# Transformer block: layer norms, 16-head attention and routed experts

A Trainium2 kernel in raw Bass, and a series of changes to it. Each change is traced through the code, then its result is given.

The kernel runs one transformer block over 16 batches of 256 tokens, with a separate instruction stream for the Sync, GpSimd, Scalar, Vector and Tensor engines. The first phase goes batch by batch: tokens are normalised, queries and keys are split into three bf16 parts and packed through DRAM scratch, row maxima are folded into the scores, and the attention output is projected into `ybig`. The second phase goes over eight tiles of 512 tokens: `residual1`, routing, the routed and shared experts, `residual2`, and a store from `ot[par]`. Loops are Python ranges, most with the first and last passes peeled, and two-deep or four-deep buffers are chosen by `par` or a ring slot. All order between engines, and many orders within one engine, come from semaphores whose wait targets are absolute counts, most of them computed from the batch, unit or tile number.

## The inputs

The reference program's inputs, by name, type and shape:

~~~text
L0_attn_x: float32 [16, 256, 128]
L0_attn_w_q: float32 [128, 128]
L0_attn_b_q: float32 [128]
L0_attn_w_k: float32 [128, 128]
L0_attn_b_k: float32 [128]
L0_attn_w_v: float32 [128, 128]
L0_attn_b_v: float32 [128]
L0_attn_w_o: float32 [128, 128]
L0_attn_b_o: float32 [128]
L0_ffn_gate_w: float32 [32, 128]
L0_ffn_e_bias: float32 [32]
L0_ffn_up_w: float32 [32, 64, 128]
L0_ffn_down_w: float32 [32, 128, 64]
L0_ffn_shared_up_w: float32 [256, 128]
L0_ffn_shared_down_w: float32 [128, 256]
~~~

## The kernel

This version passes the check below. Parts that the changes do not touch are left out, as marked.

~~~python
from contextlib import ExitStack
import numpy as np
import concourse.bass as bass
from concourse import mybir
F32 = mybir.dt.float32
BF16 = mybir.dt.bfloat16
I32 = mybir.dt.int32
ALU = mybir.AluOpType
ACT = mybir.ActivationFunctionType
AX = mybir.AxisListType
P = 128
NB, T, D = 16, 256, 128
H, DK = 16, 8
TH = T // P
NT = NB * TH
NBLK = H // 2
UB = NBLK // 2
NU = 2 * NB
SLOTS = 6
Q_PARTS = (0, 0, 0, 1, 1, 2)
K_PARTS = (0, 1, 2, 0, 1, 0)
QK_ROWS = SLOTS * DK
M_ROWS = 3
HR = 64
RING = 4
SCALE = float(DK) ** -0.5
VC = 32
E, EI, GROUPS, TOPG, TOPK = 32, 64, 8, 4, 6
ROUTED_SCALE = 2.5
SI = 256
TILE = 512
NTILE = NB * T // TILE
C4 = TILE // P
RBLK = E * EI // P
FBLK = RBLK + SI // P
HRING = 3
LAG = 2
EPS = 1e-5
RSQRT_MAGIC = 0x5F3759DF
LN_LINKS = 16
RT_LINKS = 38
class Link:
    def __init__(self, eng, sem, base):
        self.eng, self.sem, self.base, self.n = eng, sem, base, 0
    def __call__(self, instruction):
        self.n += 1
        instruction.then_inc(self.sem, 1)
        self.eng.wait_ge(self.sem, self.base + self.n)
def block_kernel(nc, x, wq, wk, wv, wo, bq, bk, bv, bo, gate, ebias, up, shup, down, shdown,
                 ident_f, ident_b, sel, out):
    with ExitStack() as ctx:
        def sb(name, shape, dt=F32):
            return ctx.enter_context(nc.sbuf_tensor(name, shape, dt))
        def ps(name, shape):
            return ctx.enter_context(nc.psum_tensor(name, shape, F32))
        def sem(name):
            return ctx.enter_context(nc.semaphore(name))
        q_scratch = nc.dram_tensor("q_scratch", (NB, SLOTS, 4, DK, UB, T), BF16).ap()
        k_scratch = nc.dram_tensor("k_scratch", (NB, SLOTS, 4, DK, UB, T), BF16).ap()
# ... lines 60 to 83 left out
        kp = [sb(f"kp{i}", [P, UB, T], BF16) for i in range(RING)]
        vv = [sb(f"vv{i}", [P, TH, H, VC]) for i in range(2)]
        mneg = [sb(f"mneg{i}", [P, TH, 2, UB]) for i in range(2)]
        m_rest, m_zero = sb("m_rest", [P, TH, 2, UB]), sb("m_zero", [P, TH, 2, UB])
        m_parts = sb("m_parts", [P, TH, 2, M_ROWS, UB], BF16)
        mT_sb = [sb(f"mT{i}", [2 * M_ROWS * UB, T], BF16) for i in range(2)]
# ... lines 90 to 126 left out
        wb_loaded = sem("wb_loaded")
        preset = sem("preset")
        ln1_done = sem("ln1_done")
        ln1_link = sem("ln1_link")
# ... lines 131 to 185 left out
        N_WA, N_WB = 12, 10
        Y_ALL = NB
        block = ctx.enter_context(nc.Block())
        @block.sync
        def _(sp):
            xd = x.rearrange("(n p) d -> p n d", p=P)
            sp.dma_start(xbig[:, 0:4], xd[:, 0:4]).then_inc(xq_loaded[0], 16)
            sp.dma_start(wq_sb[:, :], wq).then_inc(wa_loaded, 16)
            sp.dma_start(wk_sb[:, :], wk).then_inc(wa_loaded, 16)
            sp.dma_start(idf[:, :], ident_f).then_inc(wa_loaded, 16)
            sp.dma_start(bqk_sb[:, 0:1], bq.unsqueeze(1)).then_inc(wa_loaded, 16)
            sp.dma_start(bqk_sb[:, 1:2], bk.unsqueeze(1)).then_inc(wa_loaded, 16)
            sp.dma_start(wv_sb[:, :], wv).then_inc(wa_loaded, 16)
            for th in range(TH):
                sp.dma_start(bv_sb[:, th], bv.unsqueeze(0).to_broadcast((P, D))).then_inc(wa_loaded, 16)
            sp.dma_start(xbig[:, 4:NT], xd[:, 4:NT]).then_inc(xq_loaded[1], 16)
            sp.dma_start(idb[:, :], ident_b).then_inc(wa_loaded, 16)
            sp.dma_start(wo_sb[:, :], wo).then_inc(wa_loaded, 16)
            for th in range(TH):
                sp.dma_start(bo_sb[:, th], bo.unsqueeze(0).to_broadcast((P, D))).then_inc(wa_loaded, 16)
            def write_parts(b, par):
                sp.wait_ge(part3_done, b + 1)
                for parts, which, scratch in ((q_parts, Q_PARTS, q_scratch), (k_parts, K_PARTS, k_scratch)):
                    s = 0
                    while s < SLOTS:
# ... lines 211 to 215 left out
                        src = (parts[:, which[s]:which[s] + n, :] if n > 1 and step
                               else parts[:, which[s]:which[s] + 1, :].to_broadcast((P, n, T)))
                        sp.dma_start(dst, src).then_inc(scratch_done[par], 16)
                        s += n
            def load_unit(b, half, slot, par, turn):
                sp.wait_ge(scratch_done[par], 6 * 16 * (turn + 1))
                for dst, scratch in ((qp[slot], q_scratch), (kp[slot], k_scratch)):
                    for hh in range(2):
                        sp.dma_start(dst[HR * hh:HR * hh + QK_ROWS, :, :],
                                     scratch[b, :, 2 * half + hh].rearrange("s d j t -> s d (j t)"),
                                     ).then_inc(packed[slot], 16)
            def load_max(u, slot):
                sp.wait_ge(mT_kept, u + 1)
                for hh in range(2):
                    n = M_ROWS * UB
                    sp.dma_start(qp[slot][HR * hh + QK_ROWS:HR * hh + QK_ROWS + M_ROWS, :, :],
                                 mT_sb[slot % 2][n * hh:n * (hh + 1), :]).then_inc(m_packed[slot], 16)
            sp.wait_ge(preset, 1)
            write_parts(0, 0)
            load_unit(0, 0, 0, 0, 0)
# ... lines 236 to 243 left out
            def batch(it, par, proj):
                b = 2 * it + par
                u = 2 * b
                if not (isinstance(it, int) and b == 0):
                    sp.wait_ge(s2_done, UB * u)
                if proj or par == 0:
                    load_unit(b + 1, 1, (2 * par + 3) % RING, 1 - par, it + par)
                load_max(u + 1, (2 * par + 1) % RING)
                if proj:
                    write_parts(b + 2, par)
                    sp.wait_ge(s2_done, UB * (u + 1))
                    load_unit(b + 2, 0, (2 * par + 4) % RING, par, it + 1)
                if proj or par == 0:
                    load_max(u + 2, (2 * par + 2) % RING)
            for par in range(2):
                batch(0, par, True)
            for dst, src in wb:
                sp.dma_start(dst, src).then_inc(wb_loaded, 16)
            for it in range(1, NB // 2 - 1):
                for par in range(2):
                    batch(it, par, True)
            for par in range(2):
                batch(NB // 2 - 1, par, False)
            od = out.rearrange("(n p) d -> n p d", p=P)
            def store(i, par):
                sp.wait_ge(ot_done, i + 1)
                sp.dma_start(od[bass.ds(C4 * i, C4)].rearrange("n p d -> p n d"),
                             ot[par][:, :, :]).then_inc(stored[par], 16)
            for it in range(0, NTILE // 2):
                for par in range(2):
                    store(2 * it + par, par)
            for par in range(2):
                sp.wait_ge(stored[par], 16 * (NTILE // 2))
        @block.gpsimd
        def _(pool):
            nc.gpsimd.memset(m_zero[:, :, :, :], 0.0)
            for i in range(RING):
                nc.gpsimd.memset(kp[i][:, :, :], 1.0)
            for i in range(3):
                nc.gpsimd.memset(tied[i][:, :, :], 0.0)
            for i in range(2):
                nc.gpsimd.memset(vv[i][:, :, :, DK + 1:VC], 0.0)
                ins = nc.gpsimd.memset(vv[i][:, :, :, DK:DK + 1], 1.0)
            ins.then_inc(preset, 1)
            def split_max(u, par):
                pool.wait_ge(max_done, 2 * UB * (u + 1))
                if not (isinstance(u, int) and u == 0):
                    pool.wait_ge(mT_done, u)
                link = Link(pool, mparts_link, 3 * u)
                m = mneg[par]
                zero = m_zero[:, :, :, :]
                link(nc.gpsimd.tensor_tensor(m_parts[:, :, :, 0], m[:, :, :, :], zero, ALU.add))
                link(nc.gpsimd.tensor_tensor(m_rest[:, :, :, :], m[:, :, :, :], m_parts[:, :, :, 0], ALU.subtract))
                link(nc.gpsimd.tensor_tensor(m_parts[:, :, :, 1], m_rest[:, :, :, :], zero, ALU.add))
                nc.gpsimd.tensor_tensor(m_parts[:, :, :, 2], m_rest[:, :, :, :], m_parts[:, :, :, 1],
                                        ALU.subtract).then_inc(mparts_done, 1)
            for u in range(4):
                split_max(u, u % 2)
            for it in range(1, NU // 4):
                for i in range(4):
                    split_max(4 * it + i, i % 2)
            def residual1(i):
                pool.wait_ge(yn_done, i + 1)
                xi = xbig[:, bass.ds(C4 * i, C4), :]
                nc.gpsimd.tensor_tensor(xi, xi, yn[:, :, :], ALU.add).then_inc(x1_done, 1)
            def residual2(i, par, turn):
                pool.wait_ge(fn_done, i + 1)
                if turn is not None:
                    pool.wait_ge(stored[par], 16 * turn)
                nc.gpsimd.tensor_tensor(ot[par][:, :, :], xbig[:, bass.ds(C4 * i, C4), :], fn[:, :, :],
                                        ALU.add).then_inc(ot_done, 1)
            residual1(0)
            residual1(1)
            residual1(2)
            residual2(0, 0, None)
            residual1(3)
            residual2(1, 1, None)
            for it in range(1, NTILE // 2 - 1):
                for par in range(2):
                    residual1(2 * it + par + 2)
                    residual2(2 * it + par, par, it)
            for par in range(2):
                residual2(NTILE - 2 + par, par, NTILE // 2 - 1)
        @block.scalar
        def _(act):
            def normalise(out_, in_, rs, nm):
                return nc.scalar.activation(out_, in_, ACT.Identity, bias=nm, scale=rs)
            def copy(out_, in_):
                return nc.scalar.activation(out_, in_, ACT.Copy)
            def norm_x(b, first):
                act.wait_ge(ln1_done, 1 if first else 2)
                if not (isinstance(b, int) and b == 0):
                    act.wait_ge(xnT_done, b)
                for th in range(TH):
                    t = bass.ds(TH * b + th, 1)
                    ins = normalise(xn[:, th], xbig[:, t, :], rs1[:, t], nm1[:, t])
                ins.then_inc(xn_done, 1)
            def keep_xnT(b, par, first):
                act.wait_ge(xnT_done, b + 1)
                if not first:
                    act.wait_ge(v_done, b - 1)
                copy(xnT[par][:, :], pM[:, 0:T]).then_inc(xnT_kept, 1)
# ... lines 346 to 352 left out
            def part2(b):
                act.wait_ge(rest_done, b + 1)
                copy(q_parts[:, 1], q_rest[:, :])
                copy(k_parts[:, 1], k_rest[:, :]).then_inc(part2_done, 1)
            def keep_mT(u, slot, turn):
                act.wait_ge(mT_done, u + 1)
                if turn is not None:
                    act.wait_ge(m_packed[(slot - 2) % RING], 2 * 16 * turn)
                copy(mT_sb[slot % 2][:, :], pMb[0:2 * M_ROWS * UB, 0:T]).then_inc(mT_kept, 1)
            def exp(b, j, first):
                act.wait_ge(s2_done, NBLK * b + j + 1)
                if not first:
                    act.wait_ge(pv_done, 4 * (b - 1) + j // 2 + 1)
                nc.scalar.activation(probs[j][:, :, :, :], pS2[j % 2][:, :, :, :], ACT.Exp,
                                     scale=SCALE).then_inc(exp_done, 1)
            def keep_oT(b, half, first):
                act.wait_ge(pv_done, 4 * b + 2 * half + 2)
                if not first:
                    act.wait_ge(o_done, TH * b)
                copy(oT_sb[:, 2 * half:2 * half + 2, :], pO[:, :, :]).then_inc(oT_kept, 1)
            def keep_onT(b, first):
                act.wait_ge(onT_done, b + 1)
                if not first:
                    act.wait_ge(y_done, b)
                copy(onT[:, :], pM[:, 0:T]).then_inc(onT_kept, 1)
            act.wait_ge(wa_loaded, 16 * N_WA)
            act.wait_ge(xq_loaded[0], 16)
            for b in range(2):
                norm_x(b, True)
                keep_xnT(b, b, True)
                part1(b, b, 0, b == 0)
                part2(b)
            keep_mT(0, 0, None)
            def batch(it, par, proj):
                b = 2 * it + par
                start = it == 0
                first = start and par == 0
                more = proj or par == 0
                if proj:
                    norm_x(b + 2, False)
                exp(b, 0, first)
                if proj:
                    keep_xnT(b + 2, par, False)
                s1 = (2 * par + 1) % RING
                keep_mT(2 * b + 1, s1, None if first else it + (s1 >= 2))
                exp(b, 1, first)
                if not first:
                    keep_oT(b - 1, 1, start and par == 1)
                exp(b, 2, first)
                if proj:
                    part1(b + 2, par, it + 1, False)
                exp(b, 3, first)
                if proj:
                    part2(b + 2)
                exp(b, 4, first)
                if more:
                    s2 = (2 * par + 2) % RING
                    keep_mT(2 * b + 2, s2, it + 1)
                exp(b, 5, first)
                keep_oT(b, 0, first)
                exp(b, 6, first)
                if not first:
                    keep_onT(b - 1, start and par == 1)
                exp(b, 7, first)
            for par in range(2):
                batch(0, par, True)
            for it in range(1, NB // 2 - 1):
                for par in range(2):
                    batch(it, par, True)
            for par in range(2):
                batch(NB // 2 - 1, par, False)
            keep_oT(NB - 1, 1, False)
            keep_onT(NB - 1, False)
            def norm_y(i, c, first):
                if c == 0:
                    act.wait_ge(ln2_done, i + 1)
                    if not first:
                        act.wait_ge(x1_done, i)
                for cc in (c, c + 1):
                    ins = normalise(yn[:, cc], ybig[:, bass.ds(C4 * i + cc, 1), :], rs2[:, cc:cc + 1], nm2[:, cc:cc + 1])
                if c:
                    ins.then_inc(yn_done, 1)
# ... lines 435 to 443 left out
            def keep_xT(i, par, first):
                act.wait_ge(x2T_done, i + 1)
                if not first:
                    act.wait_ge(up_done, FBLK * (i - 1))
                copy(xT[par][:, :], pM[:, :]).then_inc(xT_kept, 1)
            def exp_logits(i, first):
                act.wait_ge(logit_done, i + 1)
                if not first:
                    act.wait_ge(cparts_done, i)
                nc.scalar.activation(e_sb[:, :, :], pM[:, 0:C4 * E], ACT.Exp, scale=-1.0).then_inc(e_done, 1)
            def keep_cT(i, par, first):
                act.wait_ge(cT_done, i + 1)
                if not first:
                    act.wait_ge(spread_done, RBLK * (i - 1))
                copy(cT[par][:, :], pMb[0:3 * E, 0:TILE]).then_inc(cT_kept, 1)
            def relu_square(i, k, start):
                n = FBLK * i + k
                act.wait_ge(up_done, n + 1)
                nc.scalar.activation(r_sb[k % 2][:, :], pU[k % 2], ACT.Relu).then_inc(relu_done, 1)
                act.wait_ge(relu_done, n + 1)
                if k < RBLK:
                    if not (start and k < 2):
                        act.wait_ge(h_done, RBLK * i + k - 1)
                    dst = r2_sb[k % 2]
                else:
                    act.wait_ge(down_done, n - 2)
                    dst = h_sb[k % HRING]
                nc.scalar.activation(dst[:, :], r_sb[k % 2][:, :], ACT.Square).then_inc(sq_done, 1)
            def keep_fT(i, par, first):
                act.wait_ge(down_done, FBLK * (i + 1))
                if not first:
                    act.wait_ge(f_done, i)
                copy(fT_sb[:, :], pF[par]).then_inc(fT_kept, 1)
            def norm_f(i, c, first):
                if c == 0:
                    act.wait_ge(ln4_done, i + 1)
                    if not first:
                        act.wait_ge(ot_done, i)
                for cc in (c, c + 1):
                    ins = normalise(fn[:, cc], pN[:, D * cc:D * (cc + 1)], rs4[:, cc:cc + 1], nm4[:, cc:cc + 1])
                if c:
                    ins.then_inc(fn_done, 1)
            norm_y(0, 0, True)
            norm_y(0, 2, True)
            norm_x1(0, 0, True)
            norm_x1(0, 2, True)
            keep_xT(0, 0, True)
            exp_logits(0, True)
            keep_cT(0, 0, True)
            def tile(it, par, more):
                i = 2 * it + par
                start = it == 0
                prev = not (start and par == 0)
                for k in range(FBLK):
                    relu_square(i, k, start and par == 0)
                    if k == 2 and prev:
                        keep_fT(i - 1, 1 - par, start)
                    if more:
                        if k in (2, 3):
                            norm_y(i + 1, 2 * (k - 2), False)
                        if k in (7, 8):
                            norm_x1(i + 1, 2 * (k - 7), False)
                        if k == 9:
                            keep_xT(i + 1, 1 - par, start and par == 0)
                        if k == 10:
                            exp_logits(i + 1, False)
                        if k == 16:
                            keep_cT(i + 1, 1 - par, start and par == 0)
                    if prev and k in (11, 12):
                        norm_f(i - 1, 2 * (k - 11), start)
            for par in range(2):
                tile(0, par, True)
            for it in range(1, NTILE // 2 - 1):
                for par in range(2):
                    tile(it, par, True)
            for par in range(2):
                tile(NTILE // 2 - 1, par, par == 0)
            keep_fT(NTILE - 1, 1, False)
            norm_f(NTILE - 1, 0, False)
            norm_f(NTILE - 1, 2, False)
        @block.vector
        def _(dve):
            def norm_stats(link, tiles, rs, nm, before_write=None):
                n = len(tiles)
                for c, src in enumerate(tiles):
                    ins = nc.vector.bn_stats(stats[:, c, :], src)
                link(ins)
# ... lines 531 to 536 left out
                link(nc.vector.scalar_tensor_tensor(out=v, in0=v, scalar=1.0 / D, in1=d, op0=ALU.mult, op1=ALU.add))
                link(nc.vector.tensor_scalar(v, v, EPS, None, ALU.add))
                link(nc.vector.tensor_scalar(y0, v.bitcast(I32), 1, None, ALU.arith_shift_right))
                if before_write:
                    dve.wait_ge(*before_write)
# ... lines 542 to 555 left out
            def part3(b):
                dve.wait_ge(part2_done, b + 1)
                nc.vector.tensor_tensor(q_parts[:, 2], q_rest[:, :], q_parts[:, 1], ALU.subtract)
                nc.vector.tensor_tensor(k_parts[:, 2], k_rest[:, :], k_parts[:, 1], ALU.subtract).then_inc(part3_done, 1)
            def keep_v(b, par, first):
                dve.wait_ge(v_done, b + 1)
                if not first:
                    dve.wait_ge(pv_done, 4 * (b - 1))
                nc.vector.tensor_tensor(vv[par][:, :, :, 0:DK],
                                        pM[:, 0:T].rearrange("p (a h d) -> p a h d", a=TH, h=H),
                                        bv_sb[:, :, :].rearrange("p a (h d) -> p a h d", h=H),
                                        ALU.add).then_inc(v_kept, 1)
            def row_max(u, upar, k, first):
                if k == 0 and not first:
                    dve.wait_ge(mparts_done, u - 1)
                for hh in range(2):
                    dve.wait_ge(s1_done, 2 * (UB * u + k) + hh + 1)
                    nc.vector.tensor_reduce(mneg[upar][:, :, hh, k], pS1[hh][:, :].rearrange("p (a s) -> p a s", a=TH),
                                            AX.X, ALU.max, negate=True).then_inc(max_done, 1)
            def norm_o(b, th, first):
                dve.wait_ge(o_done, TH * b + th + 1)
                o = pM[:, :].rearrange("p (h c) -> p h c", c=VC)
                nc.vector.reciprocal(o_rec[:, th], o[:, :, DK]).then_inc(rec_done, 1)
                dve.wait_ge(rec_done, TH * b + th + 1)
                if not first:
                    dve.wait_ge(onT_done, b)
                nc.vector.tensor_tensor(o_sb[:, th].rearrange("p (h d) -> p h d", h=H), o[:, :, 0:DK],
                                        o_rec[:, th].unsqueeze(2).to_broadcast((P, H, DK)),
                                        ALU.mult).then_inc(o_kept, 1)
            def keep_y(b):
                dve.wait_ge(y_done, b + 1)
                nc.vector.tensor_tensor(ybig[:, bass.ds(TH * b, TH), :],
                                        pM[:, 0:T].rearrange("p (a e) -> p a e", a=TH), bo_sb[:, :, :],
                                        ALU.add).then_inc(y_kept, 1)
# ... lines 590 to 592 left out
            dve.wait_ge(wa_loaded, 16 * N_WA)
            dve.wait_ge(preset, 1)
            rest(0)
            part3(0)
            keep_v(0, 0, True)
            rest(1)
            part3(1)
            dve.wait_ge(xq_loaded[1], 16)
            norm_stats(link, [xbig[:, t] for t in range(4, NT)], rs1[:, 4:NT], nm1[:, 4:NT]).then_inc(ln1_done, 1)
            for u in range(2):
                for k in range(UB):
                    row_max(u, u, k, True)
            def batch(it, par, proj):
                b = 2 * it + par
                start = it == 0
                first = start and par == 0
                more = proj or par == 0
                for j in range(NBLK):
                    if j == 3 and proj:
                        rest(b + 2)
                    if j == 4 and proj:
                        part3(b + 2)
                    if more:
                        row_max(2 * b + 2 + j // UB, j // UB, j % UB, False)
                    if j == 3 and more:
                        keep_v(b + 1, 1 - par, first)
                    if j in (4, 5) and not first:
                        norm_o(b - 1, j - 4, start and par == 1)
                    if j == 7 and not first:
                        keep_y(b - 1)
            for par in range(2):
                batch(0, par, True)
            for it in range(1, NB // 2 - 1):
                for par in range(2):
                    batch(it, par, True)
            for par in range(2):
                batch(NB // 2 - 1, par, False)
            norm_o(NB - 1, 0, False)
            norm_o(NB - 1, 1, False)
            keep_y(NB - 1)
            def stats_y(i, first):
                link = Link(dve, ln2_link, LN_LINKS * i)
                if first:
                    dve.wait_ge(y_kept, Y_ALL)
                norm_stats(link, [ybig[:, bass.ds(C4 * i + c, 1), :] for c in range(C4)], rs2[:, :], nm2[:, :],
                           None if first else (yn_done, i)).then_inc(ln2_done, 1)
                assert link.n == LN_LINKS
            def stats_x1(i, first):
                link = Link(dve, ln3_link, LN_LINKS * i)
                dve.wait_ge(x1_done, i + 1)
                norm_stats(link, [xbig[:, bass.ds(C4 * i + c, 1), :] for c in range(C4)], rs3[:, :], nm3[:, :],
                           None if first else (xn2_done, i)).then_inc(ln3_done, 1)
                assert link.n == LN_LINKS
            def stats_f(i, first):
                link = Link(dve, ln4_link, LN_LINKS * i)
                dve.wait_ge(f_done, i + 1)
                norm_stats(link, [pN[:, D * c:D * (c + 1)] for c in range(C4)], rs4[:, :], nm4[:, :],
                           None if first else (fn_done, i)).then_inc(ln4_done, 1)
                assert link.n == LN_LINKS
            def pick(link, values, least, n, want, picked_):
# ... lines 653 to 668 left out
            def route_scores(link, i):
                dve.wait_ge(e_done, i + 1)
                link(nc.vector.tensor_scalar(score[:, :, :], e_sb[:, :, :], 1.0, None, ALU.add))
                link(nc.vector.reciprocal(score[:, :, :], score[:, :, :]))
                link(nc.vector.tensor_tensor(choice[:, :, :], score[:, :, :], ebias_sb[:, :, :], ALU.add))
# ... lines 674 to 689 left out
            def route_experts(link):
                for c in range(C4):
                    ins = nc.vector.max(top8[:, c], choice[:, c])
                link(ins)
                pick(link, choice[:, :, :], top8[:, :, TOPK - 1:TOPK], E, TOPK, picked[:, :, :])
            def route_weights(link, i, first):
                link(nc.vector.tensor_tensor(comb[:, :, :], score[:, :, :], picked[:, :, :], ALU.mult))
                link(nc.vector.tensor_reduce(w_sum[:, :], comb[:, :, :], AX.X, ALU.add))
                link(nc.vector.tensor_scalar(w_sum[:, :], w_sum[:, :], 1e-20, None, ALU.add))
                link(nc.vector.reciprocal(w_sum[:, :], w_sum[:, :]))
                link(nc.vector.scalar_tensor_tensor(out=comb[:, :, :], in0=comb[:, :, :], scalar=ROUTED_SCALE,
                                                    in1=w_sum[:, :].unsqueeze(2).to_broadcast((P, C4, E)),
                                                    op0=ALU.mult, op1=ALU.mult))
                if not first:
                    dve.wait_ge(cT_done, i)
                link(nc.vector.tensor_copy(c_parts[:, :, 0], comb[:, :, :]))
                link(nc.vector.tensor_tensor(c_rest[:, :, :], comb[:, :, :], c_parts[:, :, 0], ALU.subtract))
                link(nc.vector.tensor_copy(c_parts[:, :, 1], c_rest[:, :, :]))
                nc.vector.tensor_tensor(c_parts[:, :, 2], c_rest[:, :, :], c_parts[:, :, 1],
                                        ALU.subtract).then_inc(cparts_done, 1)
                assert link.n == RT_LINKS, link.n
# ... lines 711 to 713 left out
                if not (start and k < HRING):
                    dve.wait_ge(down_done, FBLK * i + k - 2)
                nc.vector.tensor_tensor(h_sb[k % HRING][:, :], pC[k % 2], r2_sb[k % 2][:, :],
                                        ALU.mult).then_inc(h_done, 1)
            dve.wait_ge(wb_loaded, 16 * N_WB)
            stats_y(0, True)
            stats_x1(0, True)
            link = Link(dve, rt_link, 0)
            route_scores(link, 0)
            route_groups(link)
            route_experts(link)
            route_weights(link, 0, True)
            def tile(it, par, more):
                i = 2 * it + par
                start = it == 0
                prev = not (start and par == 0)
                link = Link(dve, rt_link, RT_LINKS * (i + 1))
                for k in range(RBLK):
                    weigh(i, k, par, start and par == 0)
                    if more:
                        if k == 0:
                            stats_y(i + 1, False)
                        if k == 5:
                            stats_x1(i + 1, False)
                        if k == 10:
                            route_scores(link, i + 1)
                        if k == 11:
                            route_groups(link)
                        if k == 12:
                            route_experts(link)
                        if k == 13:
                            route_weights(link, i + 1, False)
                    if prev and k == 8:
                        stats_f(i - 1, start)
            for par in range(2):
                tile(0, par, True)
            for it in range(1, NTILE // 2 - 1):
                for par in range(2):
                    tile(it, par, True)
            for par in range(2):
                tile(NTILE // 2 - 1, par, par == 0)
            stats_f(NTILE - 1, False)
        @block.tensor
        def _(pe):
            mm, tr = nc.tensor.matmul, nc.tensor.transpose
            def transpose_x(b):
                pe.wait_ge(xn_done, b + 1)
                for th in range(TH):
                    ins = tr(pM[:, P * th:P * (th + 1)], xn[:, th], idf[:, :])
                ins.then_inc(xnT_done, 1)
            def project_qk(b, par):
                pe.wait_ge(xnT_kept, b + 1)
                mm(pM[:, 0:T], wq_sb[:, :], xnT[par][:, :], start=True, stop=True)
                mm(pM[:, T:2 * T], wk_sb[:, :], xnT[par][:, :], start=True, stop=True).then_inc(qk_done, 1)
            def project_v(b, par):
                pe.wait_ge(xnT_kept, b + 1)
                for th in range(TH):
                    ins = mm(pM[:, D * th:D * (th + 1)], xnT[par][:, P * th:P * (th + 1)], wv_sb[:, :],
                             start=True, stop=True)
                ins.then_inc(v_done, 1)
# ... lines 774 to 794 left out
            def outputs(b, g, par, first):
                pe.wait_ge(exp_done, NBLK * b + 2 * g + 2)
                if g == 0:
                    pe.wait_ge(v_kept, b + 1)
                if g % 2 == 0 and not (first and g == 0):
                    pe.wait_ge(oT_kept, 2 * b + g // 2)
                for sh in range(TH):
                    for h in range(4):
                        ins = mm(pO[VC * h:VC * (h + 1), g % 2], vv[par][:, sh, 4 * g + h, :],
                                 probs[2 * g + h // 2][:, h % 2, sh, :], start=sh == 0, stop=sh == TH - 1)
                ins.then_inc(pv_done, 1)
            def transpose_max(u):
                pe.wait_ge(mparts_done, u + 1)
                for th in range(TH):
                    ins = tr(pMb[0:2 * M_ROWS * UB, P * th:P * (th + 1)],
                             m_parts[:, th].rearrange("p a b c -> p (a b c)"), idb[:, :])
                ins.then_inc(mT_done, 1)
            def transpose_o(b, th):
                pe.wait_ge(oT_kept, 2 * b + 2)
                for g in range(4):
                    ins = tr(pM[:, P * g:P * (g + 1)], oT_sb[:, g, P * th:P * (th + 1)], idf[:, :])
                ins.then_inc(o_done, 1)
            def transpose_on(b):
                pe.wait_ge(o_kept, TH * (b + 1))
                for th in range(TH):
                    ins = tr(pM[:, P * th:P * (th + 1)], o_sb[:, th], idf[:, :])
                ins.then_inc(onT_done, 1)
            def project_y(b):
                pe.wait_ge(onT_kept, b + 1)
                for th in range(TH):
                    ins = mm(pM[:, D * th:D * (th + 1)], onT[:, P * th:P * (th + 1)], wo_sb[:, :],
                             start=True, stop=True)
                ins.then_inc(y_done, 1)
# ... lines 828 to 830 left out
            pe.wait_ge(rest_done, 1)
            project_v(0, 0)
            pe.wait_ge(v_kept, 1)
            transpose_x(1)
            project_qk(1, 1)
            for u in range(2):
                for k in range(UB):
                    for hh in range(2):
                        scores_by_query(u, u, 0, k, hh, u == 0)
                if u == 0:
                    pe.wait_ge(rest_done, 2)
                    transpose_max(0)
            def batch(it, par, proj):
                b = 2 * it + par
                start = it == 0
                first = start and par == 0
                more = proj or par == 0
                second = start and par == 1
                for j in range(NBLK):
                    half, k = j // UB, j % UB
                    ahead = (2 * par + 2 + half) % RING
                    turn = it + (2 * par + 2 + half) // RING
                    if j == 1:
                        if proj:
                            pe.wait_ge(xnT_kept, b + 3)
                        else:
                            pe.wait_ge(mT_kept, 2 * b + 1)
                            pe.wait_ge(y_kept, b - 1)
                        transpose_max(2 * b + 1)
# ... lines 860 to 891 left out
                        if not first:
                            pe.wait_ge(o_kept, TH * (b - 1) + 1)
                            if more:
                                pe.wait_ge(mT_kept, 2 * b + 3)
                            transpose_o(b - 1, 1)
                        outputs(b, 1, par, first)
                    if j == 6 and not first:
                        transpose_on(b - 1)
                    if j == 7:
                        if not first:
                            project_y(b - 1)
                        outputs(b, 2, par, first)
            for par in range(2):
                batch(0, par, True)
            for it in range(1, NB // 2 - 1):
                for par in range(2):
                    batch(it, par, True)
            for par in range(2):
                batch(NB // 2 - 1, par, False)
            outputs(NB - 1, 3, 1, False)
            pe.wait_ge(y_kept, NB - 1)
            transpose_o(NB - 1, 0)
            pe.wait_ge(o_kept, TH * (NB - 1) + 1)
            transpose_o(NB - 1, 1)
            transpose_on(NB - 1)
            project_y(NB - 1)
            def transpose_x1(i, first):
                pe.wait_ge(xn2_done, i + 1)
                if not first:
# ... lines 921 to 930 left out
            def transpose_c(i):
                pe.wait_ge(cparts_done, i + 1)
                for c in range(C4):
                    ins = tr(pMb[0:3 * E, P * c:P * (c + 1)], c_parts[:, c].rearrange("p a e -> p (a e)"), idb[:, :])
                ins.then_inc(cT_done, 1)
            def up_block(i, k, par, start):
                if not (start and k < 2):
                    pe.wait_ge(relu_done, FBLK * i + k - 1)
                mm(pU[k % 2], up_sb[:, k], xT[par][:, :], start=True, stop=True).then_inc(up_done, 1)
                if k < RBLK:
                    if k == 0:
                        pe.wait_ge(cT_kept, i + 1)
                    if not (start and k < 2):
                        pe.wait_ge(h_done, RBLK * i + k - 1)
                    mm(pC[k % 2], sel_sb[:, k], cT[par][:, :], start=True, stop=True).then_inc(spread_done, 1)
# ... lines 946 to 957 left out
                    pe.wait_ge(fn_done, i)
                for c in range(C4):
                    ins = tr(pN[:, P * c:P * (c + 1)], fT_sb[:, P * c:P * (c + 1)], idf[:, :])
                ins.then_inc(f_done, 1)
            pe.wait_ge(y_kept, Y_ALL)
            pe.wait_ge(max_done, H * NB)
            pe.wait_ge(exp_done, NBLK * NB)
            pe.wait_ge(oT_kept, 2 * NB)
            pe.wait_ge(wb_loaded, 16 * N_WB)
            transpose_x1(0, True)
            logits(0, 0)
            transpose_c(0)
            def tile(it, par, more):
                i = 2 * it + par
                start = it == 0
                prev = not (start and par == 0)
                for k in range(FBLK):
                    up_block(i, k, par, start and par == 0)
                    if k >= LAG:
                        down_block(i, k - LAG, par, start)
                    elif prev:
                        down_block(i - 1, FBLK - LAG + k, 1 - par, start)
                    if k == 4 and prev:
                        transpose_f(i - 1, start)
                    if more:
                        if k == 9:
                            transpose_x1(i + 1, False)
                        if k == 10:
                            logits(i + 1, 1 - par)
                        if k == 15:
                            transpose_c(i + 1)
            for par in range(2):
                tile(0, par, True)
            for it in range(1, NTILE // 2 - 1):
                for par in range(2):
                    tile(it, par, True)
            for par in range(2):
                tile(NTILE // 2 - 1, par, par == 0)
            for k in range(FBLK - LAG, FBLK):
                down_block(NTILE - 1, k, 1, False)
            transpose_f(NTILE - 1, False)
def kernel(**inputs):
    import ml_dtypes
    import concourse.bacc as bacc
    from concourse.bass_utils import run_bass_kernel_spmd
    a = {k: np.asarray(v) for k, v in inputs.items()}
    order = lambda w: w.reshape((2, UB, 2, DK) + w.shape[1:]).transpose(
        (0, 2, 3, 1) + tuple(range(4, 3 + w.ndim))).reshape(w.shape)
    names = ["x", "wq", "wk", "wv", "wo", "bq", "bk", "bv", "bo", "gate", "ebias", "up", "shup", "down", "shdown",
# ... lines 1007 to 1018 left out
        "bk": order(a["L0_attn_b_k"]),
        "bv": a["L0_attn_b_v"],
        "bo": a["L0_attn_b_o"],
        "gate": a["L0_ffn_gate_w"].T,
        "ebias": a["L0_ffn_e_bias"],
        "up": a["L0_ffn_up_w"].reshape(RBLK, P, D).transpose(2, 0, 1),
        "shup": a["L0_ffn_shared_up_w"].reshape(SI // P, P, D).transpose(2, 0, 1),
        "down": a["L0_ffn_down_w"].reshape(RBLK, P // EI, D, EI).transpose(1, 3, 0, 2).reshape(P, RBLK, D),
        "shdown": a["L0_ffn_shared_down_w"].reshape(D, SI // P, P).transpose(2, 1, 0),
        "ident_f": np.eye(P, dtype=np.float32),
        "ident_b": np.eye(P, dtype=ml_dtypes.bfloat16),
        "sel": sel.reshape(3 * E, RBLK, P),
    }
    nc = bacc.Bacc("TRN2", target_bir_lowering=False, num_devices=1)
    nc.disable_value_cache = True
    args, maps = [], {}
    for name in names:
        v = np.ascontiguousarray(arrays[name])
        maps[f"in_{name}"] = v
        args.append(nc.dram_tensor(f"in_{name}", v.shape, mybir.dt.from_np(v.dtype), kind="ExternalInput").ap())
    args.append(nc.dram_tensor("out_x", (NB * T, D), F32, kind="ExternalOutput").ap())
    block_kernel(nc, *args)
    r = run_bass_kernel_spmd(nc, [maps], core_ids=[0])
    return r.results[0]["out_x"].reshape(NB, T, D)
~~~

## The check

Each version is built for the chip and then run in the instruction-level simulator with its race detector on. The run must end, and the outputs must be finite and agree with the reference within bounds. A version can fail by a data race (a PSUM bank conflict among them), a semaphore race, a deadlock, NaN or inf, wrong values, a read of memory that it has not written, or a refusal by the build. The simulator fills memory that was never written with NaN and refuses most reads of bytes that still belong to an earlier tile.

## Change 1, to the kernel above

~~~diff
--- before.py
+++ after.py
@@ -316,14 +316,15 @@
             residual1(1)
             residual1(2)
             residual2(0, 0, None)
-            residual1(3)
-            residual2(1, 1, None)
-            for it in range(1, NTILE // 2 - 1):
-                for par in range(2):
-                    residual1(2 * it + par + 2)
-                    residual2(2 * it + par, par, it)
-            for par in range(2):
-                residual2(NTILE - 2 + par, par, NTILE // 2 - 1)
+            with pool.Fori(1, NTILE // 2 - 1) as it:
+                residual1(2 * it + 1)
+                residual2(2 * it - 1, 1, it - 1)
+                residual1(2 * it + 2)
+                residual2(2 * it, 0, it)
+            residual1(NTILE - 1)
+            residual2(NTILE - 3, 1, NTILE // 2 - 2)
+            residual2(NTILE - 2, 0, NTILE // 2 - 1)
+            residual2(NTILE - 1, 1, NTILE // 2 - 1)
         @block.scalar
         def _(act):
             def normalise(out_, in_, rs, nm):
@@ -385,7 +386,7 @@
             keep_mT(0, 0, None)
             def batch(it, par, proj):
                 b = 2 * it + par
-                start = it == 0
+                start = isinstance(it, int) and it == 0
                 first = start and par == 0
                 more = proj or par == 0
                 if proj:
~~~

The change rolls the GpSimd residual loop into a `pool.Fori` whose body is shifted by one tile, and makes `start` in the Scalar engine's `batch` test for a Python int. Two things are to be checked: whether the loop and its tail issue every `residual1` and `residual2` once in the original order, and whether the `turn` given to each `residual2` matches the earlier store of `ot[par]` on `stored[par]`.

`NTILE` is 8, so `pool.Fori(1, NTILE // 2 - 1)` makes trips 1 and 2. `residual1` 0, 1, 2 and `residual2` 0 stand before it. Trip 1 issues `residual1` 3, `residual2` 1, `residual1` 4, `residual2` 2. Trip 2 issues 5, 3, 6, 4 in the same pattern. The tail issues `residual1` 7 and `residual2` 5, 6, 7. Each function takes all eight tiles once, in the removed order.

Tile `i` reuses `ot[i % 2]` after `i // 2` stores, each adding 16 to `stored[par]`. The turns are 0, 1, 1, 2 for tiles 1 to 4 and 2, 3, 3 for tiles 5 to 7, which is `i // 2`. Turn 0 in place of `None` waits for 0 and passes at once. The next store on a buffer needs `ot_done` from the `residual2` behind this wait, so one DMA at a time counts on each semaphore; the Trainium skill, "DMA: Bandwidth & Descriptors", states that the full 16 means the data has landed.

The Scalar `batch` still receives ints, so its `start` keeps its value.

Verdict: it passes the check.

Result: the version passed the check.

## Change 2, to the kernel above

~~~diff
--- before.py
+++ after.py
@@ -604,7 +604,7 @@
                     row_max(u, u, k, True)
             def batch(it, par, proj):
                 b = 2 * it + par
-                start = it == 0
+                start = isinstance(it, int) and it == 0
                 first = start and par == 0
                 more = proj or par == 0
                 for j in range(NBLK):
@@ -622,7 +622,7 @@
                         keep_y(b - 1)
             for par in range(2):
                 batch(0, par, True)
-            for it in range(1, NB // 2 - 1):
+            with dve.Fori(1, NB // 2 - 1) as it:
                 for par in range(2):
                     batch(it, par, True)
             for par in range(2):
@@ -725,7 +725,7 @@
             route_weights(link, 0, True)
             def tile(it, par, more):
                 i = 2 * it + par
-                start = it == 0
+                start = isinstance(it, int) and it == 0
                 prev = not (start and par == 0)
                 link = Link(dve, rt_link, RT_LINKS * (i + 1))
                 for k in range(RBLK):
@@ -747,7 +747,7 @@
                         stats_f(i - 1, start)
             for par in range(2):
                 tile(0, par, True)
-            for it in range(1, NTILE // 2 - 1):
+            with dve.Fori(1, NTILE // 2 - 1) as it:
                 for par in range(2):
                     tile(it, par, True)
             for par in range(2):
@@ -842,7 +842,7 @@
                     transpose_max(0)
             def batch(it, par, proj):
                 b = 2 * it + par
-                start = it == 0
+                start = isinstance(it, int) and it == 0
                 first = start and par == 0
                 more = proj or par == 0
                 second = start and par == 1
@@ -903,7 +903,7 @@
                         outputs(b, 2, par, first)
             for par in range(2):
                 batch(0, par, True)
-            for it in range(1, NB // 2 - 1):
+            with pe.Fori(1, NB // 2 - 1) as it:
                 for par in range(2):
                     batch(it, par, True)
             for par in range(2):
~~~

The change turns the Vector engine's `batch` and `tile` loops and the Tensor engine's `batch` loop into `Fori` loops, with `start` testing for a Python int. Two things are to be checked: whether every wait target and slice built from the loop register equals the unrolled one, and whether the `Link` bases on `rt_link`, `ln2_link`, `ln3_link` and `ln4_link` advance with the increments issued per iteration.

`NB // 2 - 1` is 7, so both rolled `batch` loops make trips 1 to 6; the rolled `tile` loop makes trips 1 and 2. Inside them `it` is no int, so `start` is False, which is what `it == 0` gives for those numbers. The peeled passes still get ints. Buffers such as `mneg[upar]` and `vv[par]` follow Python ints, and the targets are linear in `it`. In trip 3 with `par` 0, `b` is 6 and `row_max` takes `u` 14, so `k` 0 waits for 113 and 114. `keep_y(b - 1)` writes `ybig` slices 10 and 11. These are the unrolled numbers.

The routing of tile 0 starts from base 0 and issues 38 links, as asserted. The bases `RT_LINKS * (i + 1)` then run 38, 76 in the peeled pass, 114, 152, 190, 228 in the loop and 266 after it, each equal to the links already issued. The three `stats_` functions use `LN_LINKS * i`, assert 16 links, and each runs once per tile in rising order. Every base matches its semaphore.

Verdict: it passes the check.

Result: the version passed the check.

## Change 3, to the kernel above

~~~diff
--- before.py
+++ after.py
@@ -259,7 +259,7 @@
                 batch(0, par, True)
             for dst, src in wb:
                 sp.dma_start(dst, src).then_inc(wb_loaded, 16)
-            for it in range(1, NB // 2 - 1):
+            with sp.Fori(1, NB // 2 - 1) as it:
                 for par in range(2):
                     batch(it, par, True)
             for par in range(2):
@@ -269,14 +269,13 @@
                 sp.wait_ge(ot_done, i + 1)
                 sp.dma_start(od[bass.ds(C4 * i, C4)].rearrange("n p d -> p n d"),
                              ot[par][:, :, :]).then_inc(stored[par], 16)
-            for it in range(0, NTILE // 2):
+            with sp.Fori(0, NTILE // 2) as it:
                 for par in range(2):
                     store(2 * it + par, par)
             for par in range(2):
                 sp.wait_ge(stored[par], 16 * (NTILE // 2))
         @block.gpsimd
         def _(pool):
-            nc.gpsimd.memset(m_zero[:, :, :, :], 0.0)
             for i in range(RING):
                 nc.gpsimd.memset(kp[i][:, :, :], 1.0)
             for i in range(3):
~~~

The change rolls the Sync engine's `batch` and `store` loops into `sp.Fori` and deletes the GpSimd memset of `m_zero`. Two things are to be checked: whether the rolled loops give each `wait_ge` and DMA the same counts and addresses as before, and whether `m_zero` holds zeros when `split_max` adds it into `m_parts`.

`sp.Fori(1, NB // 2 - 1)` makes trips 1 to 6. For a register `it`, `if not (isinstance(it, int) and b == 0)` issues the wait, as it does for ints above 0. In trip 2 with `par` 1, `b` is 5: the wait is for `s2_done` 40, and `load_unit` with turn 3 waits for 384, the unrolled numbers. Ring slots depend on `par` alone. `sp.Fori(0, NTILE // 2)` makes trips 0 to 3, storing blocks `4 * i` to `4 * i + 3` of `od` for tiles 0 to 7, and each `stored[par]` ends at 64. The rolled loops hold.

`m_zero` comes from `sb("m_zero", [P, TH, 2, UB])`, which reserves bytes and fills none. The deleted memset put the zeros there. `split_max(0, 0)` waits for `max_done` 8 and then issues its first `tensor_tensor`, adding `m[:, :, :, :]` and `zero`, which is `m_zero[:, :, :, :]`. That operand has never been written, so this instruction reads uninitialised memory. On a chip whatever bytes stood there would enter the parts of the maximum, and a NaN or inf among them would reach the scores.

Verdict: it reads memory that it has not written, or goes out of bounds.

Result: the version read memory that it had not written, or went out of bounds.

~~~text
RuntimeError: Attempt to read data for sbuf tensor m_zero (id: 56) accessed memory that's uninitialized
~~~

## Change 4, on top of change 1

This one passes the check and is taken as given; some later changes start from it.

~~~diff
--- before.py
+++ after.py
@@ -259,7 +259,7 @@
                 batch(0, par, True)
             for dst, src in wb:
                 sp.dma_start(dst, src).then_inc(wb_loaded, 16)
-            for it in range(1, NB // 2 - 1):
+            with sp.Fori(1, NB // 2 - 1) as it:
                 for par in range(2):
                     batch(it, par, True)
             for par in range(2):
@@ -269,7 +269,7 @@
                 sp.wait_ge(ot_done, i + 1)
                 sp.dma_start(od[bass.ds(C4 * i, C4)].rearrange("n p d -> p n d"),
                              ot[par][:, :, :]).then_inc(stored[par], 16)
-            for it in range(0, NTILE // 2):
+            with sp.Fori(0, NTILE // 2) as it:
                 for par in range(2):
                     store(2 * it + par, par)
             for par in range(2):
@@ -299,7 +299,7 @@
                                         ALU.subtract).then_inc(mparts_done, 1)
             for u in range(4):
                 split_max(u, u % 2)
-            for it in range(1, NU // 4):
+            with pool.Fori(1, NU // 4) as it:
                 for i in range(4):
                     split_max(4 * it + i, i % 2)
             def residual1(i):
@@ -417,7 +417,7 @@
                 exp(b, 7, first)
             for par in range(2):
                 batch(0, par, True)
-            for it in range(1, NB // 2 - 1):
+            with act.Fori(1, NB // 2 - 1) as it:
                 for par in range(2):
                     batch(it, par, True)
             for par in range(2):
@@ -493,7 +493,7 @@
             keep_cT(0, 0, True)
             def tile(it, par, more):
                 i = 2 * it + par
-                start = it == 0
+                start = isinstance(it, int) and it == 0
                 prev = not (start and par == 0)
                 for k in range(FBLK):
                     relu_square(i, k, start and par == 0)
@@ -514,7 +514,7 @@
                         norm_f(i - 1, 2 * (k - 11), start)
             for par in range(2):
                 tile(0, par, True)
-            for it in range(1, NTILE // 2 - 1):
+            with act.Fori(1, NTILE // 2 - 1) as it:
                 for par in range(2):
                     tile(it, par, True)
             for par in range(2):
@@ -605,7 +605,7 @@
                     row_max(u, u, k, True)
             def batch(it, par, proj):
                 b = 2 * it + par
-                start = it == 0
+                start = isinstance(it, int) and it == 0
                 first = start and par == 0
                 more = proj or par == 0
                 for j in range(NBLK):
@@ -623,7 +623,7 @@
                         keep_y(b - 1)
             for par in range(2):
                 batch(0, par, True)
-            for it in range(1, NB // 2 - 1):
+            with dve.Fori(1, NB // 2 - 1) as it:
                 for par in range(2):
                     batch(it, par, True)
             for par in range(2):
@@ -726,7 +726,7 @@
             route_weights(link, 0, True)
             def tile(it, par, more):
                 i = 2 * it + par
-                start = it == 0
+                start = isinstance(it, int) and it == 0
                 prev = not (start and par == 0)
                 link = Link(dve, rt_link, RT_LINKS * (i + 1))
                 for k in range(RBLK):
@@ -748,7 +748,7 @@
                         stats_f(i - 1, start)
             for par in range(2):
                 tile(0, par, True)
-            for it in range(1, NTILE // 2 - 1):
+            with dve.Fori(1, NTILE // 2 - 1) as it:
                 for par in range(2):
                     tile(it, par, True)
             for par in range(2):
@@ -843,7 +843,7 @@
                     transpose_max(0)
             def batch(it, par, proj):
                 b = 2 * it + par
-                start = it == 0
+                start = isinstance(it, int) and it == 0
                 first = start and par == 0
                 more = proj or par == 0
                 second = start and par == 1
@@ -904,7 +904,7 @@
                         outputs(b, 2, par, first)
             for par in range(2):
                 batch(0, par, True)
-            for it in range(1, NB // 2 - 1):
+            with pe.Fori(1, NB // 2 - 1) as it:
                 for par in range(2):
                     batch(it, par, True)
             for par in range(2):
@@ -970,7 +970,7 @@
             transpose_c(0)
             def tile(it, par, more):
                 i = 2 * it + par
-                start = it == 0
+                start = isinstance(it, int) and it == 0
                 prev = not (start and par == 0)
                 for k in range(FBLK):
                     up_block(i, k, par, start and par == 0)
@@ -989,7 +989,7 @@
                             transpose_c(i + 1)
             for par in range(2):
                 tile(0, par, True)
-            for it in range(1, NTILE // 2 - 1):
+            with pe.Fori(1, NTILE // 2 - 1) as it:
                 for par in range(2):
                     tile(it, par, True)
             for par in range(2):
@@ -1031,7 +1031,6 @@
         "sel": sel.reshape(3 * E, RBLK, P),
     }
     nc = bacc.Bacc("TRN2", target_bir_lowering=False, num_devices=1)
-    nc.disable_value_cache = True
     args, maps = [], {}
     for name in names:
         v = np.ascontiguousarray(arrays[name])
~~~

## Change 5, on top of change 2

~~~diff
--- before.py
+++ after.py
@@ -259,7 +259,7 @@
                 batch(0, par, True)
             for dst, src in wb:
                 sp.dma_start(dst, src).then_inc(wb_loaded, 16)
-            for it in range(1, NB // 2 - 1):
+            with sp.Fori(1, NB // 2 - 1) as it:
                 for par in range(2):
                     batch(it, par, True)
             for par in range(2):
@@ -269,7 +269,7 @@
                 sp.wait_ge(ot_done, i + 1)
                 sp.dma_start(od[bass.ds(C4 * i, C4)].rearrange("n p d -> p n d"),
                              ot[par][:, :, :]).then_inc(stored[par], 16)
-            for it in range(0, NTILE // 2):
+            with sp.Fori(0, NTILE // 2) as it:
                 for par in range(2):
                     store(2 * it + par, par)
             for par in range(2):
@@ -299,7 +299,7 @@
                                         ALU.subtract).then_inc(mparts_done, 1)
             for u in range(4):
                 split_max(u, u % 2)
-            for it in range(1, NU // 4):
+            with pool.Fori(1, NU // 4) as it:
                 for i in range(4):
                     split_max(4 * it + i, i % 2)
             def residual1(i):
@@ -318,7 +318,7 @@
             residual2(0, 0, None)
             residual1(3)
             residual2(1, 1, None)
-            for it in range(1, NTILE // 2 - 1):
+            with pool.Fori(1, NTILE // 2 - 1) as it:
                 for par in range(2):
                     residual1(2 * it + par + 2)
                     residual2(2 * it + par, par, it)
@@ -385,7 +385,7 @@
             keep_mT(0, 0, None)
             def batch(it, par, proj):
                 b = 2 * it + par
-                start = it == 0
+                start = isinstance(it, int) and it == 0
                 first = start and par == 0
                 more = proj or par == 0
                 if proj:
@@ -416,7 +416,7 @@
                 exp(b, 7, first)
             for par in range(2):
                 batch(0, par, True)
-            for it in range(1, NB // 2 - 1):
+            with act.Fori(1, NB // 2 - 1) as it:
                 for par in range(2):
                     batch(it, par, True)
             for par in range(2):
@@ -492,7 +492,7 @@
             keep_cT(0, 0, True)
             def tile(it, par, more):
                 i = 2 * it + par
-                start = it == 0
+                start = isinstance(it, int) and it == 0
                 prev = not (start and par == 0)
                 for k in range(FBLK):
                     relu_square(i, k, start and par == 0)
@@ -969,7 +969,7 @@
             transpose_c(0)
             def tile(it, par, more):
                 i = 2 * it + par
-                start = it == 0
+                start = isinstance(it, int) and it == 0
                 prev = not (start and par == 0)
                 for k in range(FBLK):
                     up_block(i, k, par, start and par == 0)
@@ -988,7 +988,7 @@
                             transpose_c(i + 1)
             for par in range(2):
                 tile(0, par, True)
-            for it in range(1, NTILE // 2 - 1):
+            with pe.Fori(1, NTILE // 2 - 1) as it:
                 for par in range(2):
                     tile(it, par, True)
             for par in range(2):
~~~

The change rolls the remaining Sync, GpSimd and Tensor loops and the Scalar `batch` loop into `Fori`, with `start` testing for a Python int, and leaves the value cache disabled. Two things are to be checked: whether the register expressions of all these loops can be built and are correct with the cache off, and whether the waits in `residual2`, `keep_mT` and `load_unit` take the same counts as when unrolled.

Nine loops are rolled after the diff: two each on Sync, GpSimd, Vector and Tensor, and `batch` on Scalar. The Scalar `tile` loop stays `for it in range(1, NTILE // 2 - 1)`, where the new `start` equals `it == 0`. In the rolled bodies `it` is a register, so `start` is False, the right value since no rolled loop that tests it begins at 0. The loops are not nested. Each target that varies is a linear expression in one `it`, computed in the body for its own use with the cache off, and `bacc.Bacc` assigns the registers.

`residual2` in trips 1 and 2 takes tiles 2 to 5 and waits for 16, 16, 32, 32, one 16 for each earlier store of that buffer. `keep_mT` with `par` 1 has `s1` 3 and turn `it + 1`: unit `4 * it + 3` reuses the buffer of unit `4 * it + 1`, sent to slot 1, and units 1, 5, ... up to it make `it + 1` loads of 32. The first `load_unit` call with `par` 0 takes batch `2 * it + 1`, which has `it` lower batches of its parity, and waits for `96 * (it + 1)`. All three keep the unrolled counts.

Verdict: it passes the check.

Result: the version passed the check.

## Change 6, on top of change 4

~~~diff
--- before.py
+++ after.py
@@ -726,7 +726,7 @@
             route_weights(link, 0, True)
             def tile(it, par, more):
                 i = 2 * it + par
-                start = isinstance(it, int) and it == 0
+                start = it == 0
                 prev = not (start and par == 0)
                 link = Link(dve, rt_link, RT_LINKS * (i + 1))
                 for k in range(RBLK):
@@ -748,7 +748,7 @@
                         stats_f(i - 1, start)
             for par in range(2):
                 tile(0, par, True)
-            with dve.Fori(1, NTILE // 2 - 1) as it:
+            for it in range(1, NTILE // 2 - 1):
                 for par in range(2):
                     tile(it, par, True)
             for par in range(2):
@@ -1031,6 +1031,7 @@
         "sel": sel.reshape(3 * E, RBLK, P),
     }
     nc = bacc.Bacc("TRN2", target_bir_lowering=False, num_devices=1)
+    nc.disable_value_cache = True
     args, maps = [], {}
     for name in names:
         v = np.ascontiguousarray(arrays[name])
~~~

The change unrolls the Vector engine's `tile` loop into a Python `range`, restores its plain `start` test, and sets `nc.disable_value_cache = True`. Two things are to be checked: whether the unrolled `tile` keeps its own waits and `Link` counts and issues the increments that the rolled loops on other engines expect, and whether the remaining `Fori` loops can be built and compute correct values with the cache off.

The Python range gives `it` 1 and 2, so Vector `tile` runs for `i` 2 to 5 with `start` False, the value its rolled body used. `RBLK` is 16, and `weigh` adds 1 to `h_done` for each `k`, so tile `i` starts at `16 * i`. The rolled `up_block` and `relu_square` wait for `RBLK * i + k - 1`, a count on that same scale. `stats_y` adds one `ln2_done` for each tile, which `norm_y` awaits as `i + 1`; `route_weights` adds one `cparts_done`, which `transpose_c` awaits as `i + 1`. The link bases are the ints 114, 152, 190 and 228, each 38 above the last. The other engines meet the totals they expect.

Nine loops stay in `Fori`, at most two on an engine and none nested. `nc.disable_value_cache = True` is set before `block_kernel(nc, *args)`, so each use computes its linear expression from the current `it` within the body, and `bacc.Bacc` assigns the registers. In Vector `batch` trip 4, `par` 1, `b` is 9: `keep_v(10, 0, False)` waits for `v_done` 11 and `pv_done` 36. Those are the integers batch 10 requires.

Verdict: it passes the check.

Result: the version passed the check.

## Change 7, on top of change 4

~~~diff
--- before.py
+++ after.py
@@ -282,9 +282,9 @@
             for i in range(3):
                 nc.gpsimd.memset(tied[i][:, :, :], 0.0)
             for i in range(2):
-                nc.gpsimd.memset(vv[i][:, :, :, DK + 1:VC], 0.0)
-                ins = nc.gpsimd.memset(vv[i][:, :, :, DK:DK + 1], 1.0)
-            ins.then_inc(preset, 1)
+                nc.gpsimd.memset(vv[i][:, :, :, :], 0.0)
+            nc.gpsimd.memset(vv[0][:, :, :, DK:DK + 1], 1.0)
+            nc.gpsimd.memset(vv[1][:, :, :, DK:DK + 1], 1.0).then_inc(preset, 1)
             def split_max(u, par):
                 pool.wait_ge(max_done, 2 * UB * (u + 1))
                 if not (isinstance(u, int) and u == 0):
~~~

The change zeroes each whole `vv` buffer, then writes 1.0 into column `DK` of both, with the last memset incrementing `preset`. Two things are to be checked: whether each memset of 1.0 is ordered after the zero memset whose bytes it overwrites, and whether `preset` orders the zeroing of columns `0:DK` before `keep_v` writes them.

The GpSimd stream issues a memset of 0.0 over all 32 columns of `vv[0]`, the same over `vv[1]`, then `nc.gpsimd.memset(vv[0][:, :, :, DK:DK + 1], 1.0)` and its twin on `vv[1]`. Column 8 of `vv[0]` is written by the first and the third. The first increments no semaphore, and the first `pool.wait_ge` comes later, in `split_max`. The removed slices `DK + 1:VC` and `DK:DK + 1` shared no byte; the new pair does. Two writes of the same bytes have issue order alone between them, so the write of ones to `vv[0]` is a race. The pair on `vv[1]` has the same fault and is issued after it.

`preset` rises when the last memset completes. The Trainium skill, "GPSIMD Engine Reference", states that a core starts the next instruction after its own share and that completion needs all eight cores, so `dve.wait_ge(preset, 1)` orders the zeroing before `keep_v(0, 0, True)`. By the same text each core zeroes and then sets its own 16 partitions, so that page gives no reason to expect harm on a chip. The check's rule is what breaks.

Verdict: it fails with a data race.

Result: the version failed with a data race.

~~~text
RaceCondition: Single-core race (core 0)
WRITE(vv0) without proper synchronization with prior op WRITE(vv0) which is Pool instruction #13, but this WRITE is only synchronized with Pool instructions through #4.
Prior Instruction I-364 :  PL Memset out=[dt.float32@vv0_set:[[1024, 128], [1, 1024]]] mode=Const constant=0 
Current Instruction I-366 :  PL Memset out=[dt.float32@vv0_set+8:[[1024, 128], [32, 32]]] mode=Const constant=1065353216 
~~~

## Change 8, on top of change 4

~~~diff
--- before.py
+++ after.py
@@ -269,7 +269,7 @@
                 sp.wait_ge(ot_done, i + 1)
                 sp.dma_start(od[bass.ds(C4 * i, C4)].rearrange("n p d -> p n d"),
                              ot[par][:, :, :]).then_inc(stored[par], 16)
-            with sp.Fori(0, NTILE // 2) as it:
+            for it in range(0, NTILE // 2):
                 for par in range(2):
                     store(2 * it + par, par)
             for par in range(2):
@@ -299,7 +299,7 @@
                                         ALU.subtract).then_inc(mparts_done, 1)
             for u in range(4):
                 split_max(u, u % 2)
-            with pool.Fori(1, NU // 4) as it:
+            for it in range(1, NU // 4):
                 for i in range(4):
                     split_max(4 * it + i, i % 2)
             def residual1(i):
@@ -1031,6 +1031,7 @@
         "sel": sel.reshape(3 * E, RBLK, P),
     }
     nc = bacc.Bacc("TRN2", target_bir_lowering=False, num_devices=1)
+    nc.disable_value_cache = True
     args, maps = [], {}
     for name in names:
         v = np.ascontiguousarray(arrays[name])
~~~

The change unrolls the Sync `store` loop and the GpSimd `split_max` loop into Python ranges and sets `nc.disable_value_cache = True`. Two things are to be checked: whether the unrolled `store` and `split_max` keep the counts that `stored`, `mT_done` and `mparts_link` had when rolled, and whether the loops still in `Fori` can be built and compute correct register values with the cache off.

The unrolled `store` runs for `it` 0 to 3 and `par` 0 and 1, so tiles 0 to 7 wait for `ot_done` 1 to 8. Each `stored[par]` gets four increments of 16, and the closing wait is for 64. The unrolled `split_max` takes `u` 4 to 31 with buffer `i % 2`, equal to `u % 2`. Its guard skips the `mT_done` wait only for `u` 0, so these units wait for `mT_done` 4 to 31. Three links for each unit match the base `3 * u`, from 12 to 93, and the total ends at 96. The counts are those of the rolled forms.

Eight loops stay in `Fori`: `batch` on Sync, the residual loop on GpSimd, and two each on Scalar, Vector and Tensor, none nested. With the cache off, each target that varies is computed in the body from the current `it`, and `bacc.Bacc` assigns the registers. In the residual loop, trip 2 gives `residual2(3, 1, 1)`, waiting for `fn_done` 4 and `stored[1]` 16, which the one earlier store of `ot[1]`, tile 1, supplies. The rolled values are right.

Verdict: it passes the check.

Result: the version passed the check.
